# A change to a kernel

A Trainium2 kernel in raw Bass for eight cores. Each change is traced through the code before it is run; then its result is given, and at the end why.

## The inputs

From the reference program:

~~~python
kernel_name = 'mk_prb_d1_jaxref_1024_ab427d'
def setup_inputs(seed: int = 0):
    np.random.seed(seed)
    _w = jnp.asarray
    def _L0_attn_setup():
        import jax, jax.numpy as jnp
        import numpy as np
        import math
        D_MODEL = 1024
        EMB = 1024
        key = jax.random.key(seed)
        ks = jax.random.split(key, 9)
        s = 1.0 / math.sqrt(EMB)
        x = jax.random.normal(ks[0], (4, 2048, EMB), dtype=jnp.float32)
        W1 = jax.random.uniform(ks[1], (EMB, EMB), minval=-s, maxval=s)
        b1 = jax.random.uniform(ks[2], (EMB,), minval=-s, maxval=s)
        W2 = jax.random.uniform(ks[3], (EMB, EMB), minval=-s, maxval=s)
        b2 = jax.random.uniform(ks[4], (EMB,), minval=-s, maxval=s)
        W3 = jax.random.uniform(ks[5], (EMB, EMB), minval=-s, maxval=s)
        b3 = jax.random.uniform(ks[6], (EMB,), minval=-s, maxval=s)
        W4 = jax.random.uniform(ks[7], (EMB, EMB), minval=-s, maxval=s)
        b4 = jax.random.uniform(ks[8], (EMB,), minval=-s, maxval=s)
        return {'x': x, 'W1': W1, 'b1': b1, 'W2': W2, 'b2': b2, 'W3': W3, 'b3': b3, 'W4': W4, 'b4': b4}
    _L0_attn_in = _L0_attn_setup()
    def _L0_ffn_setup():
        import jax, jax.numpy as jnp
        import numpy as np
        OUT_FEATURES = 512
        IN_FEATURES = 512
        def _unfold_tt(G1, G2):
            W = jnp.einsum('abcd,cefg->abefdg', G1, G2)
            return W.reshape(OUT_FEATURES, IN_FEATURES)
        key = jax.random.key(seed)
        ks = jax.random.split(key, 5)
        std = np.sqrt(2.0 / IN_FEATURES).astype(np.float32)
        x = jax.random.normal(ks[0], (8, 4096, 2 * IN_FEATURES), dtype=jnp.float32)
        G1_R = jax.random.uniform(ks[1], (1, 32, 4, 32), jnp.float32, -std, std)
        G2_R = jax.random.uniform(ks[2], (4, 16, 1, 16), jnp.float32, -std, std)
        G1_I = jax.random.uniform(ks[3], (1, 32, 4, 32), jnp.float32, -std, std)
        G2_I = jax.random.uniform(ks[4], (4, 16, 1, 16), jnp.float32, -std, std)
        bias_real = jnp.zeros((OUT_FEATURES,), jnp.float32)
        bias_imag = jnp.zeros((OUT_FEATURES,), jnp.float32)
        return {'x': x, 'G1_R': G1_R, 'G2_R': G2_R, 'G1_I': G1_I, 'G2_I': G2_I, 'bias_real': bias_real, 'bias_imag': bias_imag}
    _L0_ffn_in = _L0_ffn_setup()
    _d = {
        "L0_attn_x": _L0_attn_in["x"],
        "L0_attn_W1": _L0_attn_in["W1"],
        "L0_attn_b1": _L0_attn_in["b1"],
        "L0_attn_W2": _L0_attn_in["W2"],
        "L0_attn_b2": _L0_attn_in["b2"],
        "L0_attn_W3": _L0_attn_in["W3"],
        "L0_attn_b3": _L0_attn_in["b3"],
        "L0_attn_W4": _L0_attn_in["W4"],
        "L0_attn_b4": _L0_attn_in["b4"],
        "L0_ffn_G1_R": _L0_ffn_in["G1_R"],
        "L0_ffn_G2_R": _L0_ffn_in["G2_R"],
        "L0_ffn_G1_I": _L0_ffn_in["G1_I"],
        "L0_ffn_G2_I": _L0_ffn_in["G2_I"],
        "L0_ffn_bias_real": _L0_ffn_in["bias_real"],
        "L0_ffn_bias_imag": _L0_ffn_in["bias_imag"],
    }
    _x0 = _d["L0_attn_x"]
    _d["L0_attn_x"] = jax.random.normal(jax.random.fold_in(jax.random.key(seed), 1), (8, 4096, 1024), dtype=_x0.dtype)
    del _x0
    return _d
~~~

## The kernel

This version passes the check below. Parts that the changes do not touch are left out, as marked.

~~~python
import numpy as np
import concourse.bass as bass
import concourse.mybir as mybir
from concourse.bass_utils import run_bass_kernel_spmd
from contextlib import ExitStack
F32 = mybir.dt.float32
BF16 = mybir.dt.bfloat16
AF = mybir.ActivationFunctionType
ALU = mybir.AluOpType
AX = mybir.AxisListType
D = 1024
NCORES = 8
SCALE = 0.03125
T = 4096
NT = T // 128
NTB = T // 512
NGRP = NT // 4
NP = NT // 2
NF1 = 28
AFOLD = 13
NPE = 8
def build_nc():
    nc = bass.Bass("TRN2", target_bir_lowering=False,
                   dynamic_dma_scratch_size=4096)
    x_d = nc.dram_tensor("x", [T, D], F32, kind="ExternalInput").ap()
    w1_d = nc.dram_tensor("W1", [D, D], F32, kind="ExternalInput").ap()
    b1_d = nc.dram_tensor("b1", [D], F32, kind="ExternalInput").ap()
    w2_d = nc.dram_tensor("W2", [D, D], F32, kind="ExternalInput").ap()
    b2_d = nc.dram_tensor("b2", [D], F32, kind="ExternalInput").ap()
    w3_d = nc.dram_tensor("W3", [D, D], F32, kind="ExternalInput").ap()
    b3_d = nc.dram_tensor("b3", [D], F32, kind="ExternalInput").ap()
    w4_d = nc.dram_tensor("W4", [D, D], F32, kind="ExternalInput").ap()
    b4_d = nc.dram_tensor("b4", [D], F32, kind="ExternalInput").ap()
    g1r_d = nc.dram_tensor("G1R", [1, 32, 4, 32], F32, kind="ExternalInput").ap()
    g2r_d = nc.dram_tensor("G2R", [4, 16, 1, 16], F32, kind="ExternalInput").ap()
    g1i_d = nc.dram_tensor("G1I", [1, 32, 4, 32], F32, kind="ExternalInput").ap()
    g2i_d = nc.dram_tensor("G2I", [4, 16, 1, 16], F32, kind="ExternalInput").ap()
    br_d = nc.dram_tensor("brl", [512], F32, kind="ExternalInput").ap()
    bi_d = nc.dram_tensor("bim", [512], F32, kind="ExternalInput").ap()
    out_d = nc.dram_tensor("out", [T, D], F32, kind="ExternalOutput").ap()
    y_d = nc.dram_tensor("y_scratch", [T, D], F32, kind="Internal").ap()
    q_d = nc.dram_tensor("q_scratch", [NGRP, 128, 4096], BF16, kind="Internal").ap()
    es = ExitStack()
    E = es.enter_context
    XT = E(nc.sbuf_tensor("XT", [128, 8, T], BF16))
    V = E(nc.sbuf_tensor("V", [128, NT, D], BF16))
    T1 = E(nc.sbuf_tensor("T1", [128, 16, 512], BF16))
    T2 = E(nc.sbuf_tensor("T2", [128, 16, 512], BF16))
    T4 = E(nc.sbuf_tensor("T4", [128, 16, 512], BF16))
    PT = E(nc.sbuf_tensor("PT", [128, 5, 16, 128], BF16))
    Et = E(nc.sbuf_tensor("Et", [128, 4096], BF16))
    gq = E(nc.sbuf_tensor("gq", [128, 2, 8, 128], BF16))
    y = E(nc.sbuf_tensor("y", [128, 2, D], F32))
    XS = E(nc.sbuf_tensor("XS", [128, 4, 128], BF16))
    XS2 = E(nc.sbuf_tensor("XS2", [128, 4, 128], BF16))
    b1c = E(nc.sbuf_tensor("b1c", [128, 8], BF16))
    cc = E(nc.sbuf_tensor("cc", [128, 9], F32))
    su = E(nc.sbuf_tensor("su", [128, 1], F32))
    rstd = E(nc.sbuf_tensor("rstd", [128, NT], F32))
    nmr = E(nc.sbuf_tensor("nmr", [128, NT], F32))
    c2 = E(nc.sbuf_tensor("c2", [128, NT], F32))
    rraw = E(nc.sbuf_tensor("rraw", [128, NT], F32))
    rrow = E(nc.sbuf_tensor("rrow", [128, NT], F32))
    mx8 = E(nc.sbuf_tensor("mx8", [128, 8], F32))
    mxv = E(nc.sbuf_tensor("mxv", [128, 1], F32))
    mxr = E(nc.sbuf_tensor("mxr", [128, 1], F32))
    ngm = E(nc.sbuf_tensor("ngm", [128, 2], F32))
    r4 = E(nc.sbuf_tensor("r4", [128, 2, 4], F32))
    fx = E(nc.sbuf_tensor("fx", [128, 1], F32))
    r2 = E(nc.sbuf_tensor("r2", [128, 2], F32))
    rsm = E(nc.sbuf_tensor("rsm", [128, 1], F32))
    rrv = E(nc.sbuf_tensor("rrv", [128, 2], F32))
    A = T4[:, :, :].rearrange("p k n -> p (k n)").rearrange("p (a n) -> p a n", a=8)
    W34 = T2[:, :, :].rearrange("p k n -> p (k n)").rearrange("p (a n) -> p a n", a=8)
    Wf = (PT[:, 2:5, :, :].rearrange("p s a n -> p (s a n)")
          .rearrange("p (q n) -> p q n", q=4))
    GT = (PT[:, 0:2, :, :].rearrange("p s a n -> p (s a n)")
          .rearrange("p (t c n) -> p t c n", t=4, c=8))
    gtflat = GT.rearrange("p t c n -> p (t c n)")
    GT7 = (T1[:, 0:8, :].rearrange("p k n -> p (k n)")
           .rearrange("p (t c n) -> p t c n", t=4, c=8))
    t1f = T1[:, :, :].rearrange("p k n -> p (k n)").bitcast(F32)
    cb = t1f[:, 2048:3072]
    ub = t1f[:, 3072:4096]
    xg = [t1f[:, 0:1024], t1f[:, 1024:2048], y[:, 0, :], Et[:, 2048:4096].bitcast(F32)]
    ylast = XT[:, 0, :].bitcast(F32).rearrange("p (h n) -> p h n", h=2)
    stage4 = [y[:, 0, :], y[:, 1, :], t1f[:, 0:1024], t1f[:, 1024:2048]]
    xsum = [XS, XS2]
    b4_in = y[:, 1, :]
# ... lines 90 to 123 left out
    ring = E(nc.psum_tensor("ring", [128, 2048], F32))
    po = E(nc.psum_tensor("po", [128, 1024], F32))
    pf = E(nc.psum_tensor("pf", [128, 1024], F32))
    bank = [ring[:, 512 * b:512 * (b + 1)] for b in range(4)]
    pt = [bank[b].bitcast(BF16).rearrange("p (j n) -> p j n", j=8) for b in range(2)]
    big = [po, pf]
    obank = [po[:, 0:512], po[:, 512:1024], pf[:, 0:512], pf[:, 512:1024]]
# ... lines 131 to 139 left out
    def sem(name):
        return E(nc.semaphore(name))
# ... lines 142 to 151 left out
    s_rraw, s_rrow = sem("rraw"), sem("rrow")
    s_add1, s_add2, s_add3 = sem("add1"), sem("add2"), sem("add3")
# ... lines 154 to 160 left out
    s_ln, s_rstd, s_w34e = sem("ln"), sem("rstd"), sem("w34e")
    s_vev, s_ae, s_gev, s_exp, s_f = sem("vev"), sem("ae"), sem("gev"), sem("exp"), sem("f")
    s_id, s_lnap, s_wsum, s_cba = sem("id"), sem("lnap"), sem("wsum"), sem("cba")
    s_xs, s_t1, s_t4 = sem("xs"), sem("t1"), sem("t4")
# ... lines 165 to 167 left out
    d_w2 = [sem(f"d_w2{k}") for k in range(4)]
    d_w1 = [sem(f"d_w1{k}") for k in range(4)]
    d_w4a = [sem(f"d_w4a{k}") for k in range(4)]
    d_w4b = sem("d_w4b")
    d_w3 = [sem(f"d_w3{k}") for k in range(8)]
    d_xg = [sem(f"d_xg{k}") for k in range(4)]
    d_xt = [sem("d_xt0"), sem("d_xt1")]
    d_xs = [sem(f"d_xs{k}") for k in range(4)]
    d_ys = [sem(f"d_ys{k}") for k in range(4)]
    d_qs = sem("d_qs")
    d_q = [sem("d_q0"), sem("d_q1")]
    d_p = [sem(f"d_p{k}") for k in range(4)]
    d_y = [sem("d_y0"), sem("d_y1")]
    d_out = [sem("d_out0"), sem("d_out1")]
    def step_groups(k):
        w2 = [("w2", k - 1)] if 1 <= k < 9 else []
        return ([("xn", k + 2)] if k + 2 < NPE else []) + w2
    groups = ([("w3", m) for m in range(8)] + [("xn", 0), ("xn", 1)]
              + [g for k in range(NT) for g in step_groups(k)])
    seq = {g: q for q, g in enumerate(groups)}
    def turned(k):
        if k < NPE:
            q = seq["xn", k]
            return s_pt[q % 2], q // 2 + 1
        return d_xt[k % 2], 16 * ((k - NPE) // 2 + 1)
    def rows(k):
        return slice(k * 128, (k + 1) * 128)
    def sb(i):
        return i % 4 if i < NF1 else i % 2
    def fills(i):
        return i // 4 + 1 if i < NF1 else NF1 // 4 + (i - NF1) // 2 + 1
    def stage(i):
        return stage4[sb(i)]
    def sync_program(e):
        for ri, g1 in enumerate((g1r_d, g1i_d)):
            e.dma_start(g1n[ri], bass.AP(g1.tensor, 0, [[32, 128], [1, 32]])
                        ).then_inc(d_g1[ri], 16)
        e.wait_ge(d_w4b, 16)
        for k in range(4):
            e.dma_start(xg[k], x_d[rows(k), :]).then_inc(d_xg[k], 16)
        for k in range(NT):
            e.wait_ge(s_lnap, k + 1)
            if k >= NPE:
                if k == 24:
                    e.wait_ge(s_am, 16)
                e.dma_start_transpose(XT[:, :, rows(k)], xnn[k % 2]).then_inc(d_xt[k % 2], 16)
            if k + 4 < NT:
                e.dma_start(xg[k % 4], x_d[rows(k + 4), :]).then_inc(d_xg[k % 4], 16)
            if k in (11, 13, 15, 17):
                p = (k - 11) // 2
# ... lines 218 to 226 left out
            elif k == 27:
# ... lines 228 to 230 left out
                e.dma_start(bias_in[:, 512:1024], bass.AP(bi_d.tensor, 0, [[0, 128], [1, 512]])
                            ).then_inc(d_bb, 16)
        def load_x(i):
            e.dma_start(stage(i), x_d[rows(i), :]).then_inc(d_xs[sb(i)], 16)
        def store_y(i):
            e.wait_ge(s_add3, i + 1)
            e.dma_start(y_d[rows(i), :], stage(i)).then_inc(d_ys[sb(i)], 16)
        def stored(i):
            e.wait_ge(d_ys[sb(i)], 16 * fills(i))
        def load_q(t):
            e.dma_start(gq[:, t % 2, :, :].rearrange("p c n -> p (c n)"),
                        q_d[t // 4][:, 1024 * (t % 4):1024 * (t % 4 + 1)]
                        ).then_inc(d_q[t % 2], 16)
        def load_y(t):
            dst = y if t < NT - 2 else ylast
            e.dma_start(dst[:, t % 2, :], y_d[rows(t), :]).then_inc(d_y[t % 2], 16)
        def turn_p(t, h):
            p, q = divmod(t, 2)
            e.wait_ge(s_nrm, 2 * t + h + 1)
            if p == 0:
                if q == 0:
                    e.wait_ge(d_qs, 16 * (NGRP - 1))
                else:
                    e.wait_ge(s_k3, NT)
            else:
                e.wait_ge(s_vp, 7 * (p - 1) + (3, 4, 5, 7)[2 * q + h])
            e.dma_start_transpose(PT[:, 2 * q + h, :, :], Et[:, 2048 * h:2048 * (h + 1)]
                                  ).then_inc(d_p[2 * q + h], 16)
        e.wait_ge(s_lnap, NT)
        load_x(0)
        load_x(2)
        load_x(3)
        e.wait_ge(s_cbe, 2)
        load_x(1)
        e.wait_ge(d_qs, 16)
        load_q(0)
        load_q(1)
        for i in range(NF1):
            store_y(i)
            if i >= 1 and i + 3 < NF1 + 2:
                stored(i - 1)
                load_x(i + 3)
        def store_out(t):
            src = y if t < NT - 2 else ylast
            e.dma_start(out_d[rows(t), :], src[:, t % 2, :]).then_inc(d_out[t % 2], 16)
        for p in range(NP):
            m = p - 1
            if m >= 1:
                e.wait_ge(d_out[0], 16 * m)
            if m >= 0:
                if m == 0:
                    stored(NT - 2)
                load_y(2 * m)
                if m >= 1:
                    e.wait_ge(s_yh, m)
                    store_out(2 * m - 1)
                    e.wait_ge(d_out[1], 16 * m)
                else:
                    stored(NT - 1)
                load_y(2 * m + 1)
            if p == 0:
                store_y(NF1)
                stored(NF1)
                load_x(NF1 + 2)
            e.wait_ge(s_smm, NTB * (2 * p) + NTB)
            if p + 1 < NP:
                load_q(2 * p + 2)
            if p == 0:
                store_y(NF1 + 1)
            turn_p(2 * p, 0)
            turn_p(2 * p, 1)
            if p == 0:
                stored(NF1 + 1)
                load_x(NF1 + 3)
                store_y(NF1 + 2)
            e.wait_ge(s_smm, NTB * (2 * p + 1) + NTB)
            if p + 1 < NP:
                load_q(2 * p + 3)
            else:
                load_y(NT - 2)
                load_y(NT - 1)
            if p == 0:
                store_y(NF1 + 3)
            if p == NP - 1:
                turn_p(2 * p + 1, 0)
                turn_p(2 * p + 1, 1)
            if m >= 0:
                e.wait_ge(s_yf, m + 1)
                store_out(2 * m)
            if p < NP - 1:
                turn_p(2 * p + 1, 0)
                turn_p(2 * p + 1, 1)
# ... lines 323 to 326 left out
        o = NT - 1
        e.dma_start(out_d[rows(o), 512:1024], ylast[:, 1, 512:1024]).then_inc(d_out[1], 16)
        e.wait_ge(s_yh, NP)
        e.dma_start(out_d[rows(o), 0:512], ylast[:, 1, 0:512]).then_inc(d_out[1], 16)
        e.wait_ge(d_out[0], 16 * NP)
        e.wait_ge(d_out[1], 16 * (NP + 1))
    def gpsimd_program(e):
        def load_pair(dst, src, k, done):
            e.dma_start(dst[:, 2 * k:2 * k + 2, :],
                        src[256 * k:256 * (k + 1), :]
                        .rearrange("(c p) n -> p c n", p=128)).then_inc(done, 16)
        def load_row(m):
            e.dma_start(W3raw[:, m, :], w3_d[rows(m), :]).then_inc(d_w3[m], 16)
        load_row(0)
        e.memset(ident[:, :], 0.0).then_inc(s_id, 1)
# ... lines 342 to 356 left out
        def ln_apply(k):
            e.wait_ge(s_nmr, k + 1)
            if k >= NPE + 2:
                e.wait_ge(d_xt[k % 2], 16 * ((k - NPE) // 2))
            elif k >= 2:
                e.wait_ge(s_xtp, k - 1)
            e.tensor_scalar(xnn[k % 2], xg[k % 4], rstd[:, k:k + 1], nmr[:, k:k + 1],
                            ALU.mult, ALU.add).then_inc(s_lnap, 1)
# ... lines 365 to 379 left out
        def x_sum(i):
            if i == 0:
                e.wait_ge(s_vmm, NT)
            elif i >= 2:
                e.wait_ge(s_k1, i - 1)
            e.tensor_tensor(xsum[i % 2][:, :, :], XT[:, 0:4, rows(i)], XT[:, 4:8, rows(i)],
                            ALU.add).then_inc(s_xs, 1)
        e.wait_ge(s_cbe, 2)
        x_sum(0)
        for i in range(NT):
            if i + 1 < NT:
                x_sum(i + 1)
            e.wait_ge(s_rraw, i + 1)
            e.tensor_tensor(stage(i), stage(i), cb, ALU.add).then_inc(s_cba, 1)
    def vector_program(e):
        def stats(k):
            s = k % 4
            e.wait_ge(d_xg[k % 4], 16 * (k // 4 + 1))
            e.bn_stats(bn6[:, s, 0:6], xg[k % 4][:, 0:512]).then_inc(s_bns, 1)
            e.bn_stats(bn6[:, s, 6:12], xg[k % 4][:, 512:1024]).then_inc(s_bns, 1)
            e.wait_ge(s_bns, 2 * k + 2)
            e.bn_aggr(bn2[:, s, :], bn6[:, s, :]).then_inc(s_bna, 1)
            e.wait_ge(s_bna, k + 1)
            e.tensor_scalar_add(vep[:, s, :], bn2[:, s, 1:2], 1e-5).then_inc(s_vep, 1)
        def shift(k):
            e.wait_ge(s_rstd, k + 1)
            e.tensor_scalar(nmr[:, k:k + 1], bn2[:, k % 4, 0:1], rstd[:, k:k + 1], -1.0,
                            ALU.mult, ALU.mult).then_inc(s_nmr, 1)
        def evict_group(g):
            kind, n = g
            if seq[g] % 2:
                return
            e.wait_ge({"w3": s_w3tp, "xn": s_xtp, "w2": s_w2tp}[kind], n + 1)
            dst = {"w3": W3T, "xn": XT, "w2": W2T}[kind]
            e.tensor_copy(dst[:, :, rows(n)], pt[0]).then_inc(s_pt[0], 1)
        def step(k):
            if k + 3 < NT:
                shift(k + 3)
            for g in step_groups(k):
                evict_group(g)
            if k + 4 < NT:
                stats(k + 4)
# ... lines 422 to 470 left out
        for k in range(NT):
            step(k)
            if k == 10:
                e.wait_ge(s_cm, 1)
                e.tensor_copy(cc[:, :], bank[2][:, 0:9]).then_inc(s_c, 1)
            if 10 <= k < 17:
                weight_op(2 * k - 13)
# ... lines 478 to 480 left out
            if k == AFOLD + 8:
                for h in range(2):
                    e.wait_ge(s_ubm, 2)
                    e.tensor_copy(ub[:, 512 * h:512 * (h + 1)], bank[2 + h]).then_inc(s_ub, 1)
                e.wait_ge(s_ub, 2)
                e.reduce_sum(su[:, :], ub[:, :], axis=AX.X).then_inc(s_su, 1)
# ... lines 487 to 496 left out
        e.tensor_scalar(c2[:, :], nmr[:, :], su[:, 0:1], cc[:, 8:9],
                        ALU.mult, ALU.add).then_inc(s_c2, 1)
        def row_const(i):
            e.wait_ge(d_xs[sb(i)], 16 * fills(i))
            if i == 0:
                e.wait_ge(s_vev, NT)
                e.wait_ge(s_c2, 1)
            e.scalar_tensor_tensor(junk, stage(i), 1.0, ub, ALU.mult, ALU.mult,
                                   accum_out=rraw[:, i:i + 1]).then_inc(s_rraw, 1)
            e.wait_ge(s_rraw, i + 1)
            e.tensor_scalar(rrow[:, i:i + 1], rraw[:, i:i + 1], rstd[:, i:i + 1],
                            c2[:, i:i + 1], ALU.mult, ALU.add).then_inc(s_rrow, 1)
        def layer_adds(i):
            st = stage(i)
            e.wait_ge(s_cba, i + 1)
            e.wait_ge(s_k2, i + 1)
            e.tensor_add(st[:, 512:1024], st[:, 512:1024], obank[0]).then_inc(s_add2, 1)
            e.wait_ge(s_k1, i + 1)
            e.wait_ge(s_add2, i + 1)
            both = st.rearrange("p (h n) -> p h n", h=2)
            e.tensor_add(both, both, obank[1].unsqueeze(1).broadcast_to([128, 2, 512])
                         ).then_inc(s_add1, 1)
            e.wait_ge(s_k3, i + 1)
            e.wait_ge(s_add1, i + 1)
            e.tensor_sub(st[:, 0:512], st[:, 0:512], obank[2]).then_inc(s_add3, 1)
        def t3_part(c):
            ks = slice(4 * c, 4 * c + 4)
            e.tensor_sub(b12[:, ks, :], b22[:, ks, :], b12[:, ks, :]).then_inc(s_t3, 1)
        def t2_part(c):
            ks = slice(4 * c, 4 * c + 4)
            e.wait_ge(s_t3, c + 1)
            e.tensor_add(T2[:, ks, :], b12[:, ks, :], b11[:, ks, :]).then_inc(s_t2, 1)
        def t4_part(c):
            ks = slice(4 * c, 4 * c + 4)
            if c == 0:
                e.wait_ge(s_t2, 4)
            e.tensor_sub(T4[:, ks, :], b21[:, ks, :], T2[:, ks, :]).then_inc(s_t4, 1)
        def t1_part(c):
            ks = slice(4 * c, 4 * c + 4)
            if c == 0:
                e.wait_ge(s_t2, 4)
                e.wait_ge(s_cba, NT)
                e.wait_ge(s_rraw, NT)
                e.wait_ge(d_qs, 16 * NGRP)
            e.tensor_sub(T1[:, ks, :], b22[:, ks, :], T2[:, ks, :]).then_inc(s_t1, 1)
        row_const(0)
        for i in range(NF1):
            if i + 1 < NF1:
                row_const(i + 1)
            layer_adds(i)
        def block_max(t, b):
            e.wait_ge(s_smm, NTB * t + b + 1)
            e.reduce_max(mx8[:, b:b + 1], bank[b % 4], axis=AX.X).then_inc(s_smx, 1)
        def running_max(t, h):
            n = 2 * t + h
            e.wait_ge(s_smx, NTB * t + 4 * h + 4)
            e.reduce_max(mxv[:, :], mx8[:, 0:4 * h + 4], axis=AX.X).then_inc(s_mxv, 1)
            e.wait_ge(s_mxv, n + 1)
            e.wait_ge(s_rrow, t + 1)
            e.tensor_scalar_add(mxr[:, :], mxv[:, :], rrow[:, t:t + 1]).then_inc(s_mxr, 1)
            e.wait_ge(s_mxr, n + 1)
            if t >= 1 and h == 0:
                e.wait_ge(s_f, t)
            e.tensor_scalar(ngm[:, h:h + 1], mxr[:, :], rrow[:, t:t + 1], -SCALE,
                            ALU.subtract, ALU.mult).then_inc(s_ngm, 1)
        def normalize(t):
# ... lines 563 to 566 left out
            e.wait_ge(s_r2, t + 1)
            e.wait_ge(s_f, t + 1)
            e.tensor_scalar(rsm[:, :], r2[:, 0:1], fx[:, 0:1], r2[:, 1:2],
                            ALU.mult, ALU.add).then_inc(s_rs, 1)
            e.wait_ge(s_rs, t + 1)
            e.reciprocal(rrv[:, 1:2], rsm[:, :]).then_inc(s_rr, 1)
            e.wait_ge(s_rr, t + 1)
            e.tensor_scalar_mul(rrv[:, 0:1], rrv[:, 1:2], fx[:, 0:1]).then_inc(s_fr, 1)
            e.wait_ge(s_fr, t + 1)
            for h in range(2):
# ... lines 577 to 579 left out
        def sums_13(m):
            e.wait_ge(d_p[2], 16 * (m + 1))
            e.wait_ge(d_p[3], 16 * (m + 1))
            if m >= 1:
                e.wait_ge(s_vp, 7 * (m - 1) + 6)
            e.tensor_add(slot[4], slot[2], slot[3]).then_inc(s_s1, 1)
            e.wait_ge(d_p[0], 16 * (m + 1))
            e.tensor_sub(slot[2], slot[0], slot[2]).then_inc(s_s3, 1)
        def sum_2(m):
            e.wait_ge(s_s1, m + 1)
            e.wait_ge(s_vp, 7 * m + 1)
            e.tensor_sub(slot[0], slot[4], slot[0]).then_inc(s_s2, 1)
        def sum_4(m):
            e.wait_ge(s_s2, m + 1)
            e.wait_ge(d_p[1], 16 * (m + 1))
            e.wait_ge(s_vp, 7 * m + 2)
            e.tensor_sub(slot[1], slot[1], slot[0]).then_inc(s_s4, 1)
        def yq(m, r, c):
            return (y if m < NP - 1 else ylast)[:, r, 512 * c:512 * (c + 1)]
        def add_p1(m):
            e.wait_ge(d_y[0], 16 * (m + 1))
            e.wait_ge(s_vp, 7 * m + 1)
            e.tensor_add(yq(m, 0, 0), yq(m, 0, 0), R).then_inc(s_ya, 1)
        def add_p2(m):
            e.wait_ge(s_vp, 7 * m + 2)
            e.wait_ge(s_ya, m + 1)
            e.tensor_add(yq(m, 0, 0), yq(m, 0, 0), W0).then_inc(s_yb, 1)
        def add_p6(m):
            e.wait_ge(d_y[1], 16 * (m + 1))
            e.wait_ge(s_vp, 7 * m + 3)
            e.tensor_add(yq(m, 1, 0), yq(m, 1, 0), R).then_inc(s_yc, 1)
        def add_p3(m):
            e.wait_ge(s_vp, 7 * m + 4)
            e.tensor_add(yq(m, 0, 1), yq(m, 0, 1), W1).then_inc(s_yd, 1)
        def add_p7(m):
            e.wait_ge(s_vp, 7 * m + 5)
            e.tensor_add(yq(m, 1, 1), yq(m, 1, 1), W2).then_inc(s_ye, 1)
        def add_p5(m):
            e.wait_ge(s_vp, 7 * m + 6)
            e.wait_ge(s_yd, m + 1)
            e.wait_ge(s_ye, m + 1)
            right = (y if m < NP - 1 else ylast)[:, :, 512:1024]
            e.tensor_add(right, right, R.unsqueeze(1).broadcast_to([128, 2, 512])
                         ).then_inc(s_yf, 1)
        def add_p4(m):
            e.wait_ge(s_vp, 7 * m + 7)
            e.wait_ge(s_yc, m + 1)
            e.tensor_add(yq(m, 1, 0), yq(m, 1, 0), W2).then_inc(s_yh, 1)
        for p in range(NP):
            m = p - 1
            for s in range(4):
                t, h = 2 * p + s // 2, s % 2
                block_max(t, 4 * h)
                if p == 0:
                    t3_part(s)
                elif s == 0:
                    if m >= 1:
                        add_p4(m - 1)
                elif s == 2:
                    add_p6(m)
                elif s == 3 and p < NP - 1:
                    add_p7(m)
                block_max(t, 4 * h + 1)
                block_max(t, 4 * h + 2)
                if p == 0:
                    row_const(NF1 + s)
                block_max(t, 4 * h + 3)
                running_max(t, h)
                if p == 0:
                    layer_adds(NF1 + s)
                    t2_part(s)
                elif s == 0:
                    sums_13(m)
                    add_p1(m)
                    sum_2(m)
                elif s == 1:
                    sum_4(m)
                    add_p2(m)
                elif s == 2:
                    add_p3(m)
                elif p == NP - 1:
                    add_p7(m)
                if p == 1:
                    for c in (2 * (s % 2), 2 * (s % 2) + 1):
                        t1_part(c) if s < 2 else t4_part(c)
                if h == 1:
                    normalize(t)
# ... lines 667 to 680 left out
    def scalar_program(e):
        def ln_rstd(k):
            e.wait_ge(s_vep, k + 1)
            e.activation(sd1[:, k % 4, :], vep[:, k % 4, :], AF.Ln).then_inc(s_ln, 1)
            e.wait_ge(s_ln, k + 1)
            e.activation(rstd[:, k:k + 1], sd1[:, k % 4, :], AF.Exp,
                         scale=-0.5).then_inc(s_rstd, 1)
        def evict_group(g):
            kind, n = g
            if seq[g] % 2 == 0:
                return
            e.wait_ge({"w3": s_w3tp, "xn": s_xtp, "w2": s_w2tp}[kind], n + 1)
            dst = {"w3": W3T, "xn": XT, "w2": W2T}[kind]
            e.activation(dst[:, :, rows(n)], pt[1], AF.Identity).then_inc(s_pt[1], 1)
        def evict_v(k):
            e.wait_ge(s_vmm, k + 1)
            e.activation(V[:, k, :], big[(k + 1) % 2][:, :], AF.Identity).then_inc(s_vev, 1)
        def step(k):
            if k >= 1:
                evict_v(k - 1)
            for g in step_groups(k):
                evict_group(g)
            if AFOLD <= k < AFOLD + 8:
                for n in (2 * (k - AFOLD), 2 * (k - AFOLD) + 1):
                    e.wait_ge(s_am, n + 1)
                    e.activation(A[:, k - AFOLD, 512 * (n % 2):512 * (n % 2 + 1)],
                                 bank[2 + n % 2], AF.Identity).then_inc(s_ae, 1)
            if k + 4 < NT:
                ln_rstd(k + 4)
        def evict_chunk(n):
            g, c = divmod(n, 8)
            src = bank[c % 4] if g < NGRP - 1 else obank[3]
            dst = GT if g < NGRP - 1 else GT7
            e.wait_ge(s_gmm, n + 1)
            if n == 0:
                e.wait_ge(s_wdv, 28)
                e.wait_ge(s_c, 1)
            elif n == 8 * (NGRP - 1):
                for k in (NF1 - 2, NF1 - 1):
                    e.wait_ge(d_ys[sb(k)], 16 * fills(k))
            elif c == 0:
                e.wait_ge(d_qs, 16 * g)
            e.activation(dst[:, :, c, :], src.rearrange("p (t n) -> p t n", t=4),
                         AF.Identity, bias=cc[:, c:c + 1]).then_inc(s_gev, 1)
            if c == 7:
                e.wait_ge(s_gev, n + 1)
                e.dma_start(q_d[g], dst.rearrange("p t c n -> p (t c n)")).then_inc(d_qs, 16)
        def evict_w34(n0, n1):
            for n in range(n0, n1):
                m, h = fold[n]
                hs = slice(512 * h, 512 * (h + 1))
                e.wait_ge(s_w34m, n + 1)
                e.activation(W34[:, m, hs] if m < 8 else cb[:, hs], obank[n % 4],
                             AF.Identity).then_inc(s_w34e, 1)
        for ri, g2 in enumerate((g2r_d, g2i_d)):
            e.dma_start(g2n[ri], bass.AP(g2.tensor, 0, [[16, 64], [1, 16]])).then_inc(d_g2, 16)
# ... lines 737 to 761 left out
        evict_w34(17, 18)
        evict_group(("xn", 1))
        for k in range(NT - 1):
            step(k)
            if k == NT - 2:
                for n in range(8):
                    evict_chunk(n)
        evict_v(NT - 2)
        evict_v(NT - 1)
        for n in range(8, 8 * (NGRP - 1)):
            evict_chunk(n)
        for t in range(NT):
            for h in range(2):
                n = 2 * t + h
                if n < 4:
                    evict_chunk(8 * (NGRP - 1) + 2 * n)
                e.wait_ge(s_ngm, n + 1)
                if t == 0 and h == 0:
                    e.wait_ge(d_xt[0], 16 * ((NT - NPE) // 2))
                    e.wait_ge(d_xt[1], 16 * ((NT - NPE) // 2))
                elif t >= 1:
                    e.wait_ge(d_p[2 * ((t - 1) % 2) + h], 16 * ((t - 1) // 2 + 1))
                for v in range(2):
                    a = 2048 * h + 1024 * v
                    e.activation(Et[:, a:a + 1024], ring[:, 1024 * v:1024 * (v + 1)], AF.Exp,
                                 bias=ngm[:, h:h + 1], scale=SCALE,
                                 accum_out=r4[:, t % 2, 2 * h + v:2 * h + v + 1]
                                 ).then_inc(s_exp, 1)
                if n < 4:
                    evict_chunk(8 * (NGRP - 1) + 2 * n + 1)
            e.activation(fx[:, :], ngm[:, 0:1], AF.Exp, bias=ngm[:, 1:2], scale=-1.0
                         ).then_inc(s_f, 1)
    def tensor_program(e):
        def turn(g):
            kind, n = g
            q = seq[g]
            if kind == "xn":
                e.wait_ge(s_lnap, n + 1)
                src, done = xnn[n % 2], s_xtp
            else:
                d_w, raw, done = {"w3": (d_w3[n], W3raw, s_w3tp),
                                  "w2": (d_w2[n // 2], W2raw, s_w2tp)}[kind]
                e.wait_ge(d_w, 16)
                src = raw[:, n, :]
            if q >= 2:
                e.wait_ge(s_pt[q % 2], q // 2)
            for j in range(8):
                tp = e.transpose(pt[q % 2][:, j, :], src[:, rows(j)], ident[:, :])
            tp.then_inc(done, 1)
        def v_half(k, h):
            if h == 0:
                e.wait_ge(*turned(k))
                if k == 0:
                    e.wait_ge(s_w34e, 18)
                else:
                    e.wait_ge(s_vev, k - 1)
            for j in range(8):
                mm = e.matmul(big[(k + 1) % 2][:, h * 512:(h + 1) * 512],
                              XT[:, j, rows(k)], W34[:, j, h * 512:(h + 1) * 512],
                              start=(j == 0), stop=(j == 7))
            if h == 1:
                mm.then_inc(s_vmm, 1)
        def g_chunk(n):
            g, c = divmod(n, 8)
            if n == 0:
                e.wait_ge(s_ae, 16)
                for k in (0, 1):
                    e.wait_ge(s_pt[k], (len(groups) - 1 - k) // 2 + 1)
                e.wait_ge(s_ub, 2)
            elif g == NGRP - 1:
                e.wait_ge(s_gev, n)
            elif n >= 4:
                e.wait_ge(s_gev, n - 3)
            for k in range(8):
                mm = e.matmul(bank[c % 4] if g < NGRP - 1 else obank[3], A[:, k, rows(c)],
                              XT[:, k, g * 512:(g + 1) * 512],
                              start=(k == 0), stop=(k == 7))
            mm.then_inc(s_gmm, 1)
        e.wait_ge(s_idf, 1)
        turn(("w3", 0))
        turn(("w3", 1))
        for ri in range(2):
            e.wait_ge(s_g1e, ri + 1)
            for q in range(4):
                mm = e.matmul(gps[ri][:, rows(q)],
                              g1e[ri][:, q].rearrange("p d g -> p (d g)"), identF,
                              start=True, stop=True)
            mm.then_inc(s_gtp, 1)
        turn(("w3", 2))
        turn(("w3", 3))
# ... lines 852 to 855 left out
        for ri in range(2):
            mm = e.matmul(g2ps[ri], g2e[ri].rearrange("p d g -> p (d g)"), identF[0:64, 0:64],
                          start=True, stop=True)
        mm.then_inc(s_gtp, 1)
        for p in range(4):
            e.wait_ge(d_w4a[p], 16)
            for m in range(4):
# ... lines 863 to 867 left out
                if p == 3:
                    mm.then_inc(s_w34m, 1)
        def fold34(n0, n1):
            for n in range(n0, n1):
# ... lines 872 to 879 left out
                for j in range(8):
                    mm = e.matmul(obank[n % 4],
                                  W3T[:, j, rows(m)] if m < 8 else b3rep[:, j, :],
                                  W4half[h][:, j, :], start=(j == 0), stop=(j == 7))
                mm.then_inc(s_w34m, 1)
        turn(("w3", 4))
        fold34(4, 5)
# ... lines 887 to 896 left out
        def small_c():
            for b in range(2):
                e.wait_ge(s_pt[b], (len(groups) - 1 - b) // 2 + 1)
            for m in range(8):
                for j in range(8):
                    e.matmul(bank[2][:, m:m + 1], W2T[:, j, rows(m)], b1c[:, j:j + 1],
                             start=(j == 0), stop=(j == 7))
            for j in range(8):
                mm = e.matmul(bank[2][:, 8:9], b2rep[:, j, :], b1c[:, j:j + 1],
                              start=(j == 0), stop=(j == 7))
            mm.then_inc(s_cm, 1)
        def a_block(m):
            e.wait_ge(d_w1t[m // 2], 32)
            for h in range(2):
                if m >= 1:
                    e.wait_ge(s_ae, 2 * m + h - 1)
                elif h == 0:
                    e.wait_ge(s_c, 1)
                for j in range(8):
                    mm = e.matmul(bank[2 + h], W1T[:, j, rows(m)],
                                  W2T[:, j, h * 512:(h + 1) * 512],
                                  start=(j == 0), stop=(j == 7))
                mm.then_inc(s_am, 1)
        def u_row():
            for h in range(2):
                e.wait_ge(s_ae, 15 + h)
                for j in range(8):
                    mm = e.matmul(bank[2 + h], b2rep[:, j, :],
                                  W1T[:, j, h * 512:(h + 1) * 512],
                                  start=(j == 0), stop=(j == 7))
                mm.then_inc(s_ubm, 1)
        def layer(i):
            if i == 0:
                e.wait_ge(s_wsum, 2)
                e.wait_ge(s_vev, NT)
            else:
                e.wait_ge(s_add2, i)
            for c in range(4):
                mm = e.matmul(obank[0], XT[:, c, rows(i)], Wf[:, c, 512:1024],
                              start=(c == 0), stop=(c == 3))
            mm.then_inc(s_k2, 1)
            e.wait_ge(s_xs, i + 1)
            if i >= 1:
                e.wait_ge(s_add1, i)
            for c in range(4):
                mm = e.matmul(obank[1], xsum[i % 2][:, c, :], Wf[:, c, 0:512],
                              start=(c == 0), stop=(c == 3))
            mm.then_inc(s_k1, 1)
            if i >= 1:
                e.wait_ge(s_add3, i)
            for c in range(4):
                mm = e.matmul(obank[2], XT[:, 4 + c, rows(i)], Wf[:, c, 1024:1536],
                              start=(c == 0), stop=(c == 3))
            mm.then_inc(s_k3, 1)
        for k in range(NT - 1):
            for g in step_groups(k):
# ... lines 953 to 955 left out
            if k == NT - 2:
                for n in range(8):
                    g_chunk(n)
            v_half(k, 0)
            v_half(k, 1)
            if k == 9:
                small_c()
            elif k == AFOLD + 7:
                u_row()
        v_half(NT - 1, 0)
        v_half(NT - 1, 1)
        done = 0
        for n in range(8, 8 * (NGRP - 1)):
            g_chunk(n)
            while (n - 7) * NF1 >= (done + 1) * 8 * (NGRP - 2):
                layer(done)
                done += 1
        def scores(t, h):
            if h == 0:
                e.wait_ge(d_q[t % 2], 16 * (t // 2 + 1))
            n = 2 * t + h
            for b in range(4):
                if b % 2 == 0:
                    if n >= 1:
                        e.wait_ge(s_exp, 2 * (n - 1) + b // 2 + 1)
                    elif b == 0:
                        e.wait_ge(s_gev, 8 * (NGRP - 1))
                tb = 4 * h + b
                for c in range(8):
                    mm = e.matmul(bank[b], gq[:, t % 2, c, :],
                                  XT[:, c, tb * 512:(tb + 1) * 512],
                                  start=(c == 0), stop=(c == 7))
                mm.then_inc(s_smm, 1)
        def values(m, n0, n1):
            for n in range(n0, n1):
                k, j = divmod(n, 16)
                if j == 0:
                    if k == 0:
                        e.wait_ge(d_p[0], 16 * (m + 1))
                        if m == 0:
                            e.wait_ge(s_rraw, NT)
                            e.wait_ge(s_add3, NT)
                        else:
                            e.wait_ge(s_yf, m)
                    elif k == 1:
                        e.wait_ge(d_p[1], 16 * (m + 1))
                        if m >= 1:
                            e.wait_ge(s_yb, m)
                    elif k == 2:
                        if m == 0:
                            e.wait_ge(s_t2, 4)
                        e.wait_ge(s_s2, m + 1)
                        e.wait_ge(s_ya, m + 1)
                    elif k == 3:
                        e.wait_ge(s_s4, m + 1)
                        if m >= 1:
                            e.wait_ge(s_yd, m)
                    elif k == 4:
                        e.wait_ge(s_s3, m + 1)
                        if m >= 1:
                            e.wait_ge(s_yh, m)
                    elif k == 5:
                        if m == 0:
                            e.wait_ge(s_t1, 4)
                        e.wait_ge(s_s1, m + 1)
                        e.wait_ge(s_yc, m + 1)
                    else:
                        if m == 0:
                            e.wait_ge(s_t4, 4)
                        e.wait_ge(d_p[3], 16 * (m + 1))
                        e.wait_ge(s_ye, m + 1)
                ps = (R, W0, R, W1, W2, R, W2)[k]
                left = PT[:, (0, 1, 0, 1, 2, 4, 3)[k], j, :]
                right = (b11, b21, T2, b22, b12, T1, T4)[k][:, j, :]
                mm = e.matmul(ps, left, right, start=(j == 0 and k in (0, 1, 3, 4)),
                              stop=(j == 15), skip_group_check=(k in (2, 5, 6)))
                if j == 15:
                    mm.then_inc(s_vp, 1)
        for p in range(NP):
            for s in range(4):
                scores(2 * p + s // 2, s % 2)
                if p == 0:
                    g_chunk(8 * (NGRP - 1) + 2 * s)
                    layer(NF1 + s)
                    g_chunk(8 * (NGRP - 1) + 2 * s + 1)
                elif p < NP - 1:
                    values(p - 1, 28 * s, 28 * s + 28)
                else:
                    values(p - 1, (0, 28, 52, 70)[s], (28, 52, 70, 112)[s])
        values(NP - 1, 0, 112)
    with nc.Block() as block:
        block.sync(sync_program)
        block.gpsimd(gpsimd_program)
        block.vector(vector_program)
# ... lines 1050 to 1052 left out
    nc.finalize()
    return nc
def kernel(L0_attn_x, L0_attn_W1, L0_attn_b1, L0_attn_W2, L0_attn_b2,
           L0_attn_W3, L0_attn_b3, L0_attn_W4, L0_attn_b4,
# ... lines 1057 to 1076 left out
~~~

## The check

Each version is built for the chip and then run in the instruction-level simulator with its race detector on. The run must end, and the outputs must be finite and agree with the reference within bounds. A version can fail by a data race, a semaphore race, a deadlock, NaN or inf, wrong values, a read of memory that it has not written, or a refusal by the build. The simulator fills memory that was never written with NaN and refuses most reads of bytes that still belong to an earlier tile.

## Change 1, to the kernel above

~~~diff
--- before.py
+++ after.py
@@ -16,7 +16,7 @@
 NTB = T // 512
 NGRP = NT // 4
 NP = NT // 2
-NF1 = 28
+NGE = NGRP - 2
 AFOLD = 13
 NPE = 8
 def build_nc():
@@ -77,7 +77,7 @@
     GT = (PT[:, 0:2, :, :].rearrange("p s a n -> p (s a n)")
           .rearrange("p (t c n) -> p t c n", t=4, c=8))
     gtflat = GT.rearrange("p t c n -> p (t c n)")
-    GT7 = (T1[:, 0:8, :].rearrange("p k n -> p (k n)")
+    GTL = (T1[:, 0:8, :].rearrange("p k n -> p (k n)")
            .rearrange("p (t c n) -> p t c n", t=4, c=8))
     t1f = T1[:, :, :].rearrange("p k n -> p (k n)").bitcast(F32)
     cb = t1f[:, 2048:3072]
@@ -193,9 +193,9 @@
     def rows(k):
         return slice(k * 128, (k + 1) * 128)
     def sb(i):
-        return i % 4 if i < NF1 else i % 2
+        return i % 4
     def fills(i):
-        return i // 4 + 1 if i < NF1 else NF1 // 4 + (i - NF1) // 2 + 1
+        return i // 4 + 1
     def stage(i):
         return stage4[sb(i)]
     def sync_program(e):
@@ -249,7 +249,7 @@
             e.wait_ge(s_nrm, 2 * t + h + 1)
             if p == 0:
                 if q == 0:
-                    e.wait_ge(d_qs, 16 * (NGRP - 1))
+                    e.wait_ge(d_qs, 16 * NGE)
                 else:
                     e.wait_ge(s_k3, NT)
             else:
@@ -265,9 +265,9 @@
         e.wait_ge(d_qs, 16)
         load_q(0)
         load_q(1)
-        for i in range(NF1):
+        for i in range(NT):
             store_y(i)
-            if i >= 1 and i + 3 < NF1 + 2:
+            if i >= 1 and i + 3 < NT:
                 stored(i - 1)
                 load_x(i + 3)
         def store_out(t):
@@ -279,38 +279,26 @@
                 e.wait_ge(d_out[0], 16 * m)
             if m >= 0:
                 if m == 0:
-                    stored(NT - 2)
+                    stored(NT - 4)
                 load_y(2 * m)
                 if m >= 1:
                     e.wait_ge(s_yh, m)
                     store_out(2 * m - 1)
                     e.wait_ge(d_out[1], 16 * m)
                 else:
-                    stored(NT - 1)
+                    stored(NT - 3)
                 load_y(2 * m + 1)
-            if p == 0:
-                store_y(NF1)
-                stored(NF1)
-                load_x(NF1 + 2)
             e.wait_ge(s_smm, NTB * (2 * p) + NTB)
             if p + 1 < NP:
                 load_q(2 * p + 2)
-            if p == 0:
-                store_y(NF1 + 1)
             turn_p(2 * p, 0)
             turn_p(2 * p, 1)
-            if p == 0:
-                stored(NF1 + 1)
-                load_x(NF1 + 3)
-                store_y(NF1 + 2)
             e.wait_ge(s_smm, NTB * (2 * p + 1) + NTB)
             if p + 1 < NP:
                 load_q(2 * p + 3)
             else:
                 load_y(NT - 2)
                 load_y(NT - 1)
-            if p == 0:
-                store_y(NF1 + 3)
             if p == NP - 1:
                 turn_p(2 * p + 1, 0)
                 turn_p(2 * p + 1, 1)
@@ -540,8 +528,8 @@
                 e.wait_ge(d_qs, 16 * NGRP)
             e.tensor_sub(T1[:, ks, :], b22[:, ks, :], T2[:, ks, :]).then_inc(s_t1, 1)
         row_const(0)
-        for i in range(NF1):
-            if i + 1 < NF1:
+        for i in range(NT):
+            if i + 1 < NT:
                 row_const(i + 1)
             layer_adds(i)
         def block_max(t, b):
@@ -641,12 +629,9 @@
                     add_p7(m)
                 block_max(t, 4 * h + 1)
                 block_max(t, 4 * h + 2)
-                if p == 0:
-                    row_const(NF1 + s)
                 block_max(t, 4 * h + 3)
                 running_max(t, h)
                 if p == 0:
-                    layer_adds(NF1 + s)
                     t2_part(s)
                 elif s == 0:
                     sums_13(m)
@@ -709,14 +694,14 @@
                 ln_rstd(k + 4)
         def evict_chunk(n):
             g, c = divmod(n, 8)
-            src = bank[c % 4] if g < NGRP - 1 else obank[3]
-            dst = GT if g < NGRP - 1 else GT7
+            src = bank[c % 4] if g < NGE else obank[c % 4]
+            dst = GT if g < NGE else GTL
             e.wait_ge(s_gmm, n + 1)
             if n == 0:
                 e.wait_ge(s_wdv, 28)
                 e.wait_ge(s_c, 1)
-            elif n == 8 * (NGRP - 1):
-                for k in (NF1 - 2, NF1 - 1):
+            elif n == 8 * NGE:
+                for k in (NT - 2, NT - 1):
                     e.wait_ge(d_ys[sb(k)], 16 * fills(k))
             elif c == 0:
                 e.wait_ge(d_qs, 16 * g)
@@ -768,13 +753,11 @@
                     evict_chunk(n)
         evict_v(NT - 2)
         evict_v(NT - 1)
-        for n in range(8, 8 * (NGRP - 1)):
+        for n in range(8, 8 * NGE):
             evict_chunk(n)
         for t in range(NT):
             for h in range(2):
                 n = 2 * t + h
-                if n < 4:
-                    evict_chunk(8 * (NGRP - 1) + 2 * n)
                 e.wait_ge(s_ngm, n + 1)
                 if t == 0 and h == 0:
                     e.wait_ge(d_xt[0], 16 * ((NT - NPE) // 2))
@@ -787,10 +770,12 @@
                                  bias=ngm[:, h:h + 1], scale=SCALE,
                                  accum_out=r4[:, t % 2, 2 * h + v:2 * h + v + 1]
                                  ).then_inc(s_exp, 1)
+                if h == 1:
+                    e.activation(fx[:, :], ngm[:, 0:1], AF.Exp, bias=ngm[:, 1:2], scale=-1.0
+                                 ).then_inc(s_f, 1)
                 if n < 4:
-                    evict_chunk(8 * (NGRP - 1) + 2 * n + 1)
-            e.activation(fx[:, :], ngm[:, 0:1], AF.Exp, bias=ngm[:, 1:2], scale=-1.0
-                         ).then_inc(s_f, 1)
+                    for c in range(4):
+                        evict_chunk(8 * NGE + 4 * n + c)
     def tensor_program(e):
         def turn(g):
             kind, n = g
@@ -828,12 +813,14 @@
                 for k in (0, 1):
                     e.wait_ge(s_pt[k], (len(groups) - 1 - k) // 2 + 1)
                 e.wait_ge(s_ub, 2)
-            elif g == NGRP - 1:
-                e.wait_ge(s_gev, n)
-            elif n >= 4:
+            elif n == 8 * NGE:
+                e.wait_ge(s_add2, NT)
+                e.wait_ge(s_add1, NT)
+                e.wait_ge(s_add3, NT)
+            elif n >= 4 and not 8 * NGE < n < 8 * NGE + 4:
                 e.wait_ge(s_gev, n - 3)
             for k in range(8):
-                mm = e.matmul(bank[c % 4] if g < NGRP - 1 else obank[3], A[:, k, rows(c)],
+                mm = e.matmul((bank if g < NGE else obank)[c % 4], A[:, k, rows(c)],
                               XT[:, k, g * 512:(g + 1) * 512],
                               start=(k == 0), stop=(k == 7))
             mm.then_inc(s_gmm, 1)
@@ -965,9 +952,9 @@
         v_half(NT - 1, 0)
         v_half(NT - 1, 1)
         done = 0
-        for n in range(8, 8 * (NGRP - 1)):
+        for n in range(8, 8 * NGE):
             g_chunk(n)
-            while (n - 7) * NF1 >= (done + 1) * 8 * (NGRP - 2):
+            while (n - 7) * NT >= (done + 1) * 8 * (NGE - 1):
                 layer(done)
                 done += 1
         def scores(t, h):
@@ -979,7 +966,7 @@
                     if n >= 1:
                         e.wait_ge(s_exp, 2 * (n - 1) + b // 2 + 1)
                     elif b == 0:
-                        e.wait_ge(s_gev, 8 * (NGRP - 1))
+                        e.wait_ge(s_gev, 8 * NGE)
                 tb = 4 * h + b
                 for c in range(8):
                     mm = e.matmul(bank[b], gq[:, t % 2, c, :],
@@ -993,8 +980,7 @@
                     if k == 0:
                         e.wait_ge(d_p[0], 16 * (m + 1))
                         if m == 0:
-                            e.wait_ge(s_rraw, NT)
-                            e.wait_ge(s_add3, NT)
+                            e.wait_ge(s_gev, 8 * NGRP)
                         else:
                             e.wait_ge(s_yf, m)
                     elif k == 1:
@@ -1035,9 +1021,8 @@
             for s in range(4):
                 scores(2 * p + s // 2, s % 2)
                 if p == 0:
-                    g_chunk(8 * (NGRP - 1) + 2 * s)
-                    layer(NF1 + s)
-                    g_chunk(8 * (NGRP - 1) + 2 * s + 1)
+                    for c in range(4):
+                        g_chunk(8 * NGE + 4 * s + c)
                 elif p < NP - 1:
                     values(p - 1, 28 * s, 28 * s + 28)
                 else:
~~~

### Trace

1. The diff in order.
- `NF1 = 28` becomes `NGE = NGRP - 2`, so NGE = 6 (NT = 32, NGRP = 8, NTB = 8, NP = 16).
- `GT7` is renamed `GTL`, same bytes, `T1[:, 0:8, :]`.
- `sb`/`fills` become i%4 and i//4+1.
- `turn_p` waits `d_qs` 16*NGE = 96 (was 112).
- The sync loop runs over all 32 rows; the p == 0 loads and stores go; `stored(28)` and `stored(29)` guard the first `load_y`.
- Vector: all `row_const`/`layer_adds` move before the block loop.
- Scalar: groups 6 and 7 leave `obank[c % 4]` for GTL, four chunks after each of the first four exps; `fx` moves ahead of them.
- Tensor: `g_chunk` waits, 32 layers inside chunks 8..47, `scores` waits `s_gev` 48, `values` waits `s_gev` 64, chunks 48..63 run in p = 0.

2. Stages. `stage4` is y0, y1, t1f 0:1024, t1f 1024:2048. The first loads are 0, 2, 3, 1. At i = 1, `stored(0)` waits `d_ys[0]` 16, then `load_x(4)` fills slot 0. At i = 14, `stored(13)` waits `d_ys[1]` 64, then row 17 goes into slot 1. At i = 28, `stored(27)` waits `d_ys[3]` 112, then row 31 is loaded; i = 29..31 only store. Each slot is filled 8 times, and `row_const(31)` waits `d_xs[3]` 128, which matches.

3. `load_y(0)` overwrites y[:,0], slot 0, whose last store is row 28: `stored(28)` waits `d_ys[0]` 128. `load_y(1)` has `d_ys[1]` 128. Sync waits for no store of row 30 or 31 before reading them back, but scalar's `n == 8 * NGE` branch waits `d_ys[2]` and `d_ys[3]` to 128 before `s_gev` passes 48. Tensor waits on `s_gev` 49 at chunk 52, and later `s_smm` values reach sync long before `load_y(30)`.

4. Layer count. `(n - 7) * 32 >= (done + 1) * 40`: n = 8 gives 32, no layer; n = 9 gives 64, layer 0; n = 47 gives 1280, so done reaches 32. All layers are issued. Layer 0 waits `s_vev` 32, and each later layer waits the previous `s_add2`, `s_add1`, `s_add3`. Vector runs `row_const(i + 1)` and then `layer_adds(i)`; gpsimd's `s_cba` needs only `s_rraw` i+1. No cycle appears.

5. PSUM for chunks 48..63. Chunk 48 waits `s_add2`, `s_add1`, `s_add3` at 32, which frees obank 0..2; obank[3] was last read by the V evictions, covered by layer 0's `s_vev` 32. Chunks 49..51 take fresh banks with no wait. Chunk 52 waits `s_gev` 49, so chunk 48 has been evicted from obank[0]; chunk 63 waits `s_gev` 60, so chunk 59 is out of obank[3]. Ring banks: `scores(0, 0)` waits `s_gev` 48, after every ring eviction. `values(0)` waits `s_gev` 64, after every obank read. The definitions of R, W0, W1, W2 are left out.

6. Is removing `wait_ge(s_rraw, NT)` from `values` harmful? Vector itself waits `s_rraw` 32 in `row_const(31)` before `layer_adds(31)`, whose `s_add3` chunk 48 waits for. It is covered.

7. Deadlock in p = 0. Tensor does scores(0,0), chunks 48..51, scores(0,1), chunks 52..55. Scalar does exp(0,0), evicts 48..51, exp(0,1), `fx`, evicts 52..55. scores(0,1) needs `s_exp` 1 and 2 from exp(0,0); exp(0,1) needs `s_ngm` 2 from scores(0,1). exp(1,0) needs `d_p[0]` 16, hence `s_nrm` 1, hence `s_f` 1, now issued before the evictions. Sync has already stored all rows, so `d_ys` reaches 128. It progresses.

8. GTL reuse. Chunk 56 waits `d_qs` 16*7 = 112, the full sum of the DMAs for groups 0..6, so group 6 has left GTL. `t1_part(0)` waits `d_qs` 128 before overwriting T1. `load_q(24)` and `load_q(28)` read groups 6 and 7 much later, behind vector's 128 wait through `s_nrm`. A (T4) is read by chunk 63 before the p = 1 scores whose `s_smm` precedes `t4_part(0)`.

9. What orders the six early DMAs against sync's `e.wait_ge(d_qs, 16 * NGE)`? For g = 1..5, scalar waits `d_qs` 16*g before evicting chunk 8g, so DMA g starts only after DMA g-1 has finished. For g = 6, chunk 48 takes the `elif n == 8 * NGE` branch, which waits only `d_ys`. Nothing on scalar waits for 96 before DMA 6. DMA 5 is issued after chunk 47, DMA 6 after chunk 55, both incrementing `d_qs` by 16 in parts.

10. Can DMA 6 be issued before sync passes 96? Chunk 55 is evicted in the scalar trip t = 0, h = 1, right after exp(0,1) and `fx`. The first scalar wait on `d_p[0]`, which would prove that `turn_p(0, 0)` had passed its `d_qs` wait, is at t = 1, h = 0, after DMA 6. Tensor's chunks 52..55 wait only `s_gev`, and nothing before them depends on `turn_p`. Sync meanwhile waits `s_nrm` 1, which follows `s_f` 1. The wait and DMA 6 are therefore unordered.

11. Comparison with the earlier order: chunks 56..63 were evicted one before and one after each exp, so DMA 7 followed the t = 1 exps, hence `d_p[0]` 16, hence sync's 112 wait. That link held DMA 7's increments away from the wait; the change removes it for DMA 6.

12. Consequence. From 80, increments of DMA 5 and DMA 6 can together make 96 while DMA 5 is unfinished. The Trainium skill (DMA: Bandwidth & Descriptors) states that two DMAs in flight sharing a semaphore can satisfy a wait early, and that completion is not FIFO per issuing engine. `turn_p(0, 0)` then writes PT slot 0, inside GT, which DMA 5 may still be reading. In usual timing DMA 5 ends long before, so values would survive; the fault lies in the ordering.

13. Weighing: spaces, banks, counts and progress close. The one fault is `wait_ge(d_qs, 96)`, which increments of group 5 or group 6 can meet, with a dependent overwrite of GT behind it. The semaphore ambiguity comes first, ahead of the data race that follows from it. The forecast is a semaphore race, with some doubt whether the detector treats DMAs of one scalar queue as ordered.

Verdict before the run: it fails with a semaphore race (chance of passing: 30 in 100).

### Result

The version failed with a semaphore race.

~~~text
SemaphoreRace: Activation (I-10683) increments semaphore 219:d_qs from 96 to 112 and is not ordered after SP (I-287)'s wait for it >= 96, which can be met by Activation (I-10654) (incremented it to 96) and also by this update: on hardware the wait may pass after either.
~~~

## Trying a fix

Steps 9 and 10 found it: Activation's update from 96 to 112 is group 6's DMA, Activation (I-10654) is group 5's, and SP (I-287) is `turn_p(0, 0)`. Scalar must wait for `d_qs` 96 at chunk 48; every other group start after the first already has such a wait.

~~~diff
--- before.py
+++ after.py
@@ -702,4 +702,5 @@
                 e.wait_ge(s_c, 1)
             elif n == 8 * NGE:
+                e.wait_ge(d_qs, 16 * g)
                 for k in (NT - 2, NT - 1):
                     e.wait_ge(d_ys[sb(k)], 16 * fills(k))
~~~

With g = 6 scalar waits for 96, the full sum of groups 0..5, before chunk 48, so group 6's increments follow those that sync's wait counts, and 96 proves group 5 has left GT. All six DMAs are issued before that point and need nothing later, so no cycle arises. Group 7 already waits for 112. The remaining risk is a hidden fault in left-out lines, such as where `junk` or R, W0, W1, W2 lie. Chance of passing: 88 in 100.

The patched version passed the check.

The passing run confirms that the added wait ends the report; the patched version was not run on a chip. It cures the fault: group 6's increments now follow those that make 96. Given up is overlap: scalar cannot evict chunks 48 to 55 to GTL while group 5's DMA still reads GT. The same wait before group 6's `e.dma_start(q_d[g], ...)` would order enough and keep that overlap.

## Why change 1 failed

The deciding rule is the message's: an increment that can also meet a wait is reported when it is ordered neither after that wait nor after the increments that the wait counted. Before the change, `elif c == 0` made chunk 48 wait for group 5's DMA, and the link of step 11 held back group 7's. A chip can be harmed, by the DMA page that step 12 cites: the transpose could write PT slot 0 while group 5's DMA reads GT.

The trace in hindsight. The forecast was right. Steps 9 and 10 decided it, and step 11 correctly names what guarded DMA 7 before.

Step 4 is false in "gpsimd's `s_cba` needs only `s_rraw` i+1": for i from 1 to 30 `x_sum(i + 1)` precedes it on gpsimd and waits `s_k1` i. That comes from layer i-1, so no cycle follows.

Step 12's "In usual timing DMA 5 ends long before" is a guess, not run. Its overwrite of GT is ruled out in the patched version, where a count of 96 proves that groups 0 to 5 have finished.

The message settles the doubt for these two DMAs of one scalar queue: sharing the queue does not order their increments of `d_qs` for SP's wait. Step 5 left open where R, W0, W1 and W2 lie.

To carry over. When a change regroups DMAs that share one semaphore, check for every partial-sum wait that the next DMA on that semaphore is ordered after that wait or after the increments that it counts, and look at any branch that replaces the wait which had serialized them.
